# A change to a kernel

A Trainium2 kernel in raw Bass. Each change is traced through the code before it is run; then its result is given, and at the end why.

## The inputs

The reference program's inputs, by name, type and shape:

~~~text
x: float32 [8, 256, 128]
ctx_1024: float32 [8, 256, 128]
L0_attn_W_dkv: float32 [128, 32]
L0_attn_W_uk: float32 [32, 512]
L0_attn_W_uv: float32 [32, 512]
L0_attn_W_dq: float32 [128, 64]
L0_attn_W_uq: float32 [64, 512]
L0_attn_W_qr: float32 [64, 256]
L0_attn_W_kr: float32 [128, 32]
L0_attn_W_out: float32 [512, 128]
L0_attn_idx_wq: float32 [128, 256]
L0_attn_idx_wk: float32 [128, 64]
L0_attn_idx_w: float32 [4]
L0_attn_raw_delta: float32 [16]
L0_ffn_gate_w: float32 [8, 128]
L0_ffn_w1: float32 [8, 128, 512]
L0_ffn_b1: float32 [8, 512]
L0_ffn_w2: float32 [8, 512, 128]
L0_ffn_b2: float32 [8, 128]
~~~

## The kernel

This version passes the check below. Parts that the changes do not touch are left out, as marked.

~~~python
from contextlib import ExitStack
import numpy as np
import concourse.bass as bass
from concourse import mybir
from concourse.mybir import EngineType
ALU = mybir.AluOpType
ACT = mybir.ActivationFunctionType
F32 = mybir.dt.float32
BF16 = mybir.dt.bfloat16
U32 = mybir.dt.uint32
F32R = mybir.dt.float32r
I32 = mybir.dt.int32
AX = mybir.AxisListType.X
NB, L, DM = 8, 256, 128
NH, CKV, DR, DH, CQ = 8, 32, 32, 64, 64
WIN, FAR = 64, 32
NIH = 4
RH, RD = 16, 8
NE, FF = 8, 512
TQ = 16
NT = L // TQ
T0 = WIN // TQ
SLOTS = TQ * FAR
SW = 96 + 4 * FAR
SCALE = (DH + DR) ** -0.5
EPS = 1e-5
TAKEN = -3.4e38
NS = 20
SCORES_AT = (5.5, 6, 7, 8, 9.5, 10.5, 11.5, 12.5)
LEAD_A, LEAD_C, LEAD_D = 2, 2, 4
FIRST_C = -4
def most_tiles(batches):
    return (2 * len(batches) * L + NE * 127) // 128
GROUPS = tuple((b, most_tiles(b)) for b in ((0,), (1, 2), (3, 4), (5, 6)))
DENSE = NB - 1
GROUP_OF = [next(g for g, (b, _) in enumerate(GROUPS) if n in b) for n in range(DENSE)]
FIRST_TILE = [sum(n for _, n in GROUPS[:g]) for g in range(len(GROUPS) + 1)]
TILES = FIRST_TILE[-1]
ALONE = 3
NX, NW, NO, NG = 4, 4, 3, 2
W2_AT, B2_AT = FF + FF // 128, 2 * FF + FF // 128
WB = B2_AT + DM
MOST = 16
TILE_SLOTS = (0, 2, 4, 5, 8, 10, 13, 15, 17)
LIST_SLOT, FIRST_SLOT = 2, 6
MEAN_LATE = 8
END_SLOTS = (0, 1, 2, 3, 7, 8, 9, 9.5, 10, 11, 11.5, 12, 13, 13.5, 14, 15, 15.5, 16, 17, 17.5, 18, 19)
def plan():
    at, free = {}, [(step, s) for step in range(2, NB) for s in TILE_SLOTS] + [(NB, s) for s in END_SLOTS]
    for g, (batches, most) in enumerate(GROUPS):
        for k in range(-2, most + 1):
            here = next(p for p in free if p >= (batches[-1] + 2, FIRST_SLOT))
            free.remove(here)
            at[here] = (g, k)
    ends = {g: here for here, (g, k) in at.items()}
    gather, first, second, third = {}, {}, {}, {}
    for n in range(DENSE):
        g = GROUP_OF[n]
        if g < ALONE:
            step, s = ends[g]
            s += 2 + 4 * (n - GROUPS[g][0][0])
            for table, late in ((gather, 0), (first, 3), (second, MEAN_LATE), (third, MEAN_LATE + 1)):
                table[step + (s + late) // NS, (s + late) % NS] = n
    return at, gather, first, second, third
TILE_AT, GATHER_AT, SUM_AT, MEAN_AT, NORM_AT = plan()
def constants():
    c = {}
    p = np.arange(128)
    c["ident"] = np.eye(128)
    c["key_no"] = np.stack([p, p % 64, 128 + p % 64], 1)
    def cut(t, n):
        s = np.arange(n)[None, :]
        return np.where(s <= t - WIN, 3e38, np.where(s > t, -1e30 * (1 + s / 256.0), -3e38))
    c["cut_a"] = cut(64 + p[:, None], 128)
    c["cut_b"] = cut(192 + p[:64, None], 192)
    half = DR // 2
    theta = 1.0 / 10000.0 ** (2.0 * np.arange(half) / DR)
    t = p[:, None] + 128 * np.arange(2)[None, :]
    pos = np.stack([t, t + np.maximum(0, t - (WIN - 1)), t], 1)
    ang = pos[..., None] * theta
    fac = np.array([SCALE, SCALE, 1.0])[None, :, None, None]
    two = lambda a, b: np.stack([a, b], 3).reshape(128, -1)
    co, si = np.cos(ang) * fac, np.sin(ang) * fac
    c["cos2"], c["sin2"] = two(co, co), two(si, si)
    c["ssin2"], c["scos2"] = two(-si, si), two(-co, co)
    rank = WIN + np.arange(FAR)
    ar = theta[np.arange(32) % half][:, None] * rank[None, :]
    sg = np.where(np.arange(32) < half, -1.0, 1.0)[:, None]
    z = np.zeros((32, FAR))
    c["rank_a"] = np.concatenate([z, np.cos(ar), sg * np.sin(ar), z])
    c["rank_b"] = np.concatenate([z, -np.sin(ar), sg * np.cos(ar), z])
    gam = 1.0 - np.exp(np.linspace(np.log(1 / 32.0), np.log(1 / 512.0), RH))
    base = (np.arange(0, RD, 2) + 0.4 * RD) / (1.4 * RD)
    inv = 1.0 / 10000.0 ** (np.arange(RD // 2) / (RD // 2))
    scale = base[None, None, :] ** (t[..., None] / 512.0)
    an = t[..., None] * inv
    dec = gam[None, :] ** p[:, None]
    def table(f, sc, d):
        x = np.repeat(f(an) * sc, 2, axis=-1)[:, :, None, :] * d[:, None, :, None]
        return x.reshape(128, 2, 128)
    sign = np.tile([-1.0, 1.0], 64)
    for n, sc, d in (("q", scale, dec), ("k", 1 / scale, 1 / dec)):
        c["cos_" + n] = table(np.cos, sc, d).reshape(128, 256)
        c["sin_" + n] = (table(np.sin, sc, d) * sign).reshape(128, 256)
    c["causal"] = (p[None, :] >= p[:, None]) * 1.0
    hd = p // RD
    c["carry"] = (hd[:, None] == hd[None, :]) * (gam[hd] ** 128)[:, None]
    c["variant"] = ((p[:, None] % 32) // RD == np.arange(4)[None, :]) * 1.0
    q = p // NH
    for par in range(2):
        r = np.arange(96)[None, :]
        near = (r > 16 * par + q[:, None]) & (r <= 16 * par + 64 + q[:, None])
        far = np.arange(128)[None, :] // FAR == q[:, None] % 4
        c[f"hide{par}"] = np.where(np.concatenate([near, far], 1), 0, -1e30)
    c["expert_no"] = np.tile(np.arange(8.0), (128, 1))
    c["before"] = (p[:, None] < p[None, :]) * 1.0
    c["tile_row"] = np.tile(np.repeat(np.arange(MOST) * 1.0, NE), (128, 1))
    c["nothing"] = np.zeros((128, NE))
    for size in sorted({len(b) for b, _ in GROUPS}):
        c[f"row_start{size}"] = np.tile(np.arange(size * L // 128) * 128.0, (128, NE))
    return c
class Sig:
    def __init__(self, sem, per, lead=0):
        self.sem, self.per, self.lead = sem, per, lead
    def at(self, n, k):
        return (n + self.lead) * self.per + k
class Own:
    def __init__(self, eng, sig):
        self.eng, self.sig, self.n, self.k = eng, sig, 0, 0
    def batch(self, s, n):
        self.n = n
        if s < 0:
            assert self.k in (0, self.sig.per), (self.sig.sem.name, self.k, self.sig.per)
            self.k = 0
    def did(self, ins):
        ins.then_inc(self.sig.sem, 1)
        self.k += 1
        return self.k
    def wait(self, k):
        self.eng.wait_ge(self.sig.sem, self.sig.at(self.n, k))
def four(nc, engine, row, j, top):
    return nc.values_load_multi_w_load_instructions(
        row[0:1, j:j + 4], engines=(engine,), min_val=0, max_val=top)[1]
class Inst:
    def __init__(self, n, par, half):
        self.n, self.par, self.half = n, par, half
        self.first, self.last = (isinstance(n, int) and n == k for k in (0, NB - 1))
C_USES = (("keys0", "A"), ("keys1", "A"), ("state", "V"), ("out", "V"), ("query_dims", "A"), ("queries0", "A"),
          ("scores0", "V"), ("scores1", "V"), ("scores2", "V"), ("scores3", "V"), ("queries1", "A"),
          ("scores4", "V"), ("scores5", "V"), ("scores6", "V"), ("scores7", "V"), ("retained", "V"), ("tokens", "A"))
C_AT = {name: k for k, (name, _) in enumerate(C_USES)}
C_BY = "".join(by for _, by in C_USES)
def build(nc, io, out):
    ctx = ExitStack()
    with ctx:
        sb = lambda name, shape, dt=F32: ctx.enter_context(nc.sbuf_tensor(name, shape, dt))
        pb = lambda name: ctx.enter_context(nc.psum_tensor(name, [128, 512], F32))
        def sig(name, per, lead=0):
            return Sig(ctx.enter_context(nc.semaphore(name)), per, lead)
        con = constants()
        cat, parts = {}, []
        at = 0
# ... lines 163 to 169 left out
        xs_dram = [nc.dram_tensor(f"sorted_tokens{g}", [128 * n, DM], F32, kind="Internal").ap() for g, (_, n) in enumerate(GROUPS)]
        ys_dram = [nc.dram_tensor(f"expert_rows{g}", [128 * n, DM], F32, kind="Internal").ap() for g, (_, n) in enumerate(GROUPS)]
        slots_dram = nc.dram_tensor("far_slots", [2, (L - WIN) * FAR], BF16, kind="Internal").ap()
        cst = sb("cst", [128, at])
        C = lambda name, rows=128: cst[0:rows, cat[name][0]:cat[name][1]]
# ... lines 175 to 231 left out
        lnv = sb("lnv", [128, 6, 2])
        rqn = sb("rqn", [128, 2, DM])
        r1, r2, rkn = (sb(n, [128, 2, DM]) for n in ("r1", "r2", "rkn"))
        rks, rqs = sb("rks", [128, 2, 4, 4, 32]), sb("rqs", [128, 2, 4, 4, 32])
        kS, qV = sb("kS", [128, 2, 4, 128], F32R), sb("qV", [128, 4, 4, 128], F32R)
        qT = sb("qT", [128, 128])
        st = sb("st", [128, 128])
        cnm = sb("cnm", [128, 2, 4, DM])
        rT = sb("rT", [128, L])
        lg, ex, pr8 = (sb(n, [128, 2, NE]) for n in ("lg", "ex", "pr8"))
        mx2 = sb("mx2", [128, 3, 2])
        v8, i8, f8 = sb("v8", [128, NB, 2, 8]), sb("i8", [128, 2, 8], U32), sb("f8", [128, 2, 8])
        hm, hot = sb("hm", [128, 2, 2, 2, NE]), sb("hot", [128, 2, NE], BF16)
        before, ones = sb("before", [128, 128], BF16), sb("ones", [128, 128], BF16)
        taken, place = sb("taken", [128, NE]), sb("place", [128, 2, 2, NE])
        qq, qs, slot = sb("qq", [128, 4, NE]), sb("qs", [128, 4]), sb("slot", [128, NB, 4], U32)
        most = max(NE * len(b) * L // 128 for b, _ in GROUPS)
        flag, upto, row0 = sb("flag", [128, most]), sb("upto", [128, most]), sb("row0", [128, NE])
        past, owner = sb("past", [1, MOST, NE]), sb("owner", [1, MOST])
        lrow = sb("lrow", [1, len(GROUPS), MOST], I32)
        x2T = sb("x2T", [128, L])
        acc = sb("acc", [128, 2, 2, DM])
        zt = acc[:, :, :, :].rearrange("p n t d -> p (n t d)")
        xs, xt = sb("xs", [128, NX, DM]), sb("xt", [128, 2, 128])
        wt, ht = sb("wt", [128, NW, WB]), sb("ht", [128, 2, 4, 128])
        hs = qall[:, 1 - DENSE % 2, :].rearrange("p (u f c) -> p u f c", u=2, f=4)
        accd, gg = xr[:, 1 - DENSE % 2, :, :], sb("gg", [128, 2, NE])
        ot, gb = sb("ot", [128, NO, DM]), sb("gb", [128, NG, 4, DM])
        fst, fmv, fln = sb("fst", [128, 2, 6]), sb("fmv", [128, 2, 2]), sb("fln", [128, 6, 2])
        bG, bS = pb("bG"), pb("bS")
        bM = pb("bM")
        TURNED, LATENT, WEIGHED = 0, 256, 384
        bW = [pb("bW0"), pb("bW1")]
        bC = pb("bC")
        bH = pb("bH")
        bR = pb("bR")
        d_weights, d_out_weights, d_delta, d_late, d_tables = (
            sig(n, 0) for n in ("d_weights", "d_out_weights", "d_delta", "d_late", "d_tables"))
# ... lines 270 to 313 left out
        r_lg, r_ex, r_m, r_place = (sig(n, 1, 1) for n in ("r_lg", "r_ex", "r_m", "r_place"))
# ... lines 315 to 329 left out
        def tile_no(g, k):
            return FIRST_TILE[g] + k
        def first_bank(g, t):
            return bH if g < ALONE else (bH, bG)[t % 2]
# ... lines 334 to 336 left out
                def batch(k):
                    n = step + k
                    return Inst(n, n % 2, n // 2) if 0 <= n < NB else None
                for s in range(NS):
                    def run(f, at_, k, lead, low=0):
                        for own, i in ((at_ + lead, batch(k)), (at_ + lead - NS, batch(k + 1))):
                            if i is not None and own >= low:
                                if own == low:
                                    f(low - 1, i)
                                f(own, i)
                    def part(q):
                        if (step, s) in TILE_AT:
                            tile(*TILE_AT[step, s], q)
# ... lines 350 to 392 left out
        def _(sp):
            for s_ in d_put + d_out:
                sp.sem_inc(s_.sem, s_.per * s_.lead)
            def load(group, count, pairs):
                for dst, src in pairs:
                    sp.dma_start(dst, src).then_inc(group.sem, 16)
                assert 16 * len(pairs) == count
# ... lines 400 to 421 left out
            def stage_a(s, i):
# ... lines 423 to 426 left out
                if s == 13:
# ... lines 428 to 434 left out
                    sp.wait_ge(o_ready.sem, o_ready.at(i.n - 1, 6))
                    sp.dma_start(sidx[:, :], row.rearrange("(o n) -> o n", o=1).broadcast_to([128, (L - WIN) * FAR])).then_inc(d_idx[i.par].sem, 16)
            def stage_b(s, i):
                if s == 2:
                    sp.wait_ge(c_av.sem, c_av.at(i.n - 2, 2))
                    sp.dma_start(xr[:, i.par, :, :], io["x"][i.n].rearrange("(t p) d -> p t d", p=128)).then_inc(d_cx[i.par].sem, 16)
                    sp.dma_start(cn[:, i.par, :, :], io["ctx"][i.n].rearrange("(t p) d -> p t d", p=128)).then_inc(d_cx[i.par].sem, 16)
                if s == 3 and i.first:
                    sp.wait_ge(s_zero.sem, 4)
                    for g, (_, n) in enumerate(GROUPS):
                        for r in range(0, n, 4):
                            m = min(4, n - r)
                            sp.dma_start(xs_dram[g][128 * r:128 * (r + m), :].rearrange("(p r) d -> p (r d)", p=128),
                                         zt[:, 0:128 * m]).then_inc(d_clear.sem, 16)
            def stage_c(s, i):
                pass
            def stage_d(s, i):
                pass
            experts = {}
            def load_rows(g, k):
                t = tile_no(g, k)
                if t >= NX:
                    sp.wait_ge(t_flip.sem, t_flip.at(t - NX, 1))
                sp.dma_start(xs[:, t % NX, :], xs_dram[g][128 * k:128 * k + 128, :]).then_inc(d_xs[t % NX].sem, 16)
            def load_weights(g, k):
                t = tile_no(g, k)
                if k % 4 == 0:
                    for m, v in enumerate(four(nc, EngineType.SP, lrow[:, g, :], k, NE - 1)):
                        experts[g, k + m] = v
                if t >= NW:
                    sp.wait_ge(t_out.sem, t_out.at(t - NW, 1))
                sp.dma_start(wt[:, t % NW, :], io["experts"][bass.ds(experts[g, k], 1), :, :].rearrange("o p c -> p (o c)")).then_inc(d_wt[t % NW].sem, 16)
            def load_expert(e):
                t = TILES + e
                if e < NW:
                    sp.wait_ge(t_out.sem, t_out.at(t - NW, 1))
                else:
                    sp.wait_ge(e_out.sem, e_out.at(e - NW, 1))
                sp.dma_start(wt[:, t % NW, :], io["experts"][e]).then_inc(d_wt[t % NW].sem, 16)
            def store(g, k):
                t = tile_no(g, k)
                sp.wait_ge(t_out.sem, t_out.at(t, 1))
                sp.dma_start(ys_dram[g][128 * k:128 * k + 128, :], ot[:, t % NO, :]).then_inc(d_ys[t % NO].sem, 16)
            def tile_list(g):
                sp.wait_ge(l_row.sem, l_row.at(g, 1))
                for k in range(NW - 1):
                    load_weights(g, k)
                sp.wait_ge(d_sent.sem, d_sent.at(GROUPS[g][0][-1], 64))
                for k in range(NX):
                    load_rows(g, k)
            def tile(g, k, q):
                n = GROUPS[g][1]
                if q == 0:
                    if k >= 0 and k + NW - 1 < n:
                        load_weights(g, k + NW - 1)
                    elif g == ALONE and k + NW - 1 >= n:
                        load_expert(k + NW - 1 - n)
                    if k >= 0 and k + NX < n:
                        load_rows(g, k + NX)
                    if 0 <= k - 1 < n:
                        store(g, k - 1)
            def collect(n):
                pass
            def summed(n):
                pass
            def means(n):
                pass
            def normed(n):
                sp.wait_ge(f_ln.sem, f_ln.at(n, 2))
                sp.dma_start(out[n].rearrange("(t p) d -> p t d", p=128), acc[:, n % 2, :, :]).then_inc(d_out[n % 2].sem, 16)
            def dense(e):
                if 0 < e and e + NW - 1 < NE:
                    load_expert(e + NW - 1)
            def dense_end():
                sp.wait_ge(e_ln.sem, e_ln.at(0, 2))
                sp.dma_start(out[DENSE].rearrange("(t p) d -> p t d", p=128), accd[:, :, :]).then_inc(d_out[DENSE % 2].sem, 16)
            program(stage_a, stage_b, stage_c, stage_d, tile_list, tile, collect, summed, means, normed, dense, dense_end)
            for s_ in d_out:
                sp.wait_ge(s_.sem, s_.at(NB // 2 - 1, 16))
        @block.gpsimd
        def _(pool):
# ... lines 516 to 523 left out
            TT = nc.gpsimd.tensor_tensor
# ... lines 525 to 527 left out
            def stage_a(s, i):
# ... lines 529 to 565 left out
                if s == 11:
# ... lines 567 to 569 left out
                    pool.wait_ge(g_top.sem, g_top.at(i.n, 1))
                    TT(krest[:, :], table, ktop[:, :], ALU.subtract).then_inc(g_spl.sem, 1)
                    pool.wait_ge(g_spl.sem, g_spl.at(i.n, 1))
                    two = lambda ap: ap.rearrange("p (t c) -> p t c", t=2)
# ... lines 574 to 580 left out
            def stage_b(s, i):
                pass
            def rotate(dst, src, cos, sin, t1, t2, done):
                cs, sn = (C(n).rearrange("p (t c) -> p t c", t=2) for n in (cos, sin))
                pairs = lambda ap: ap.rearrange("p t (c e) -> p t c e", e=2)
                oc.did(TT(t1[:, :, :], src, cs, ALU.mult))
                oc_last = None
                TT(pairs(t2[:, :, :])[:, :, :, 0], pairs(src)[:, :, :, 1], pairs(sn)[:, :, :, 0], ALU.mult)
                oc_last = oc.did(TT(pairs(t2[:, :, :])[:, :, :, 1], pairs(src)[:, :, :, 0], pairs(sn)[:, :, :, 1], ALU.mult))
                oc.wait(oc_last)
                TT(dst, t1[:, :, :], t2[:, :, :], ALU.add).then_inc(done.sem, 1)
# ... lines 592 to 609 left out
            def stage_d(s, i):
                pass
# ... lines 612 to 624 left out
            def tile_list(g):
                if g == 0:
                    pool.wait_ge(d_clear.sem, CLEARED)
                for n in GROUPS[g][0]:
                    pool.wait_ge(l_slot.sem, l_slot.at(n, 1))
                    pool.wait_ge(c_x2.sem, c_x2.at(n, 1))
                    for k in range(2):
                        for t in range(2):
                            nc.gpsimd.indirect_dma_start(
                                xs_dram[g][:, :], bass.IndirectOffsetOnAxis(ap=slot[:, n, 2 * k + t:2 * k + t + 1], axis=0),
                                x2[:, n, t, :], None).then_inc(d_sent.sem, 16)
            def tile(g, k, q):
                pass
            os_ = Own(pool, own_gf)
            def summed(n):
                p = n % 2
                pool.wait_ge(d_g[n % NG].sem, d_g[n % NG].at(n // NG, 64))
                pool.wait_ge(d_out[p].sem, d_out[p].at(n // 2 - 1, 16))
                os_.batch(-1, n)
                a = acc[:, p, :, :]
                rows = gb[:, n % NG, :, :].rearrange("p (r t) d -> p r t d", r=2)
                gates = v8[:, n, :, 0:2].rearrange("p t (r o) -> p r t o", o=1).broadcast_to([128, 2, 2, DM])
                os_.wait(os_.did(TT(rows, rows, gates, ALU.mult)))
                os_.wait(os_.did(TT(a, rows[:, 0, :, :], rows[:, 1, :, :], ALU.add)))
                TT(a, a, x2[:, n, :, :], ALU.add).then_inc(f_sum.sem, 1)
            def means(n):
                pass
            def normed(n):
                p = n % 2
                pool.wait_ge(f_root.sem, f_root.at(n, 1))
                for t in range(2):
                    nc.gpsimd.tensor_scalar(acc[:, p, t, :], acc[:, p, t, :], fmv[:, t, 0:1], fln[:, 5, t:t + 1],
                                            ALU.subtract, ALU.mult).then_inc(f_ln.sem, 1)
            def dense(e):
                pass
            def dense_end():
                pass
# ... lines 662 to 664 left out
        def _(pe):
            for s_ in (a_full, g_full, s_full, m_full, c_full, c_av, r_full):
                pe.sem_inc(s_.sem, s_.per * s_.lead)
            MM = nc.tensor.matmul
            ident = C("ident")
            def flip(dst, src, n, lo=0):
                return MM(dst, src, ident[lo:lo + n, lo:lo + n], is_transpose=True, start=True, stop=True)
# ... lines 672 to 700 left out
            def emptied_r():
                if "retained" in held:
                    pe.wait_ge(c_ret.sem, c_ret.at(*held["retained"]))
                if "logits" in held:
                    pe.wait_ge(r_lg.sem, r_lg.at(held["logits"], 1))
                if "counts" in held:
                    pe.wait_ge(r_place.sem, r_place.at(held["counts"], 1))
                if "flip" in held:
                    pe.wait_ge(t_xt.sem, t_xt.at(held["flip"], 1))
                if "second" in held:
                    pe.wait_ge(t_out.sem, t_out.at(held["second"], 1))
                held.clear()
            def stage_a(s, i):
                p = i.par
                def bank(u):
                    if u >= 2:
                        pe.wait_ge(a_free.sem, a_free.at(i.n, u - 1))
                    else:
                        pe.wait_ge(a_free.sem, a_free.at(i.n - 1, 14 + u))
                    return bW[(u + p) % 2]
# ... lines 721 to 775 left out
                if s in (12, 12.5, 14, 14.5):
                    t = (int(s) - 12) // 2
                    pe.wait_ge(g_q.sem, g_q.at(i.n, t + 1))
                    for hg in [int(2 * s) % 2]:
# ... lines 780 to 782 left out
                        full(last)
            def gather(i, tile):
                p, g = i.par, tile - T0
                if tile % 2 == 0:
# ... lines 787 to 820 left out
            def far_latents(i, tile):
                g = tile - T0
                for c in range(4):
                    o = LATENT + 32 * c
                    flip(bM[:, o:o + 32], gs[0:32, g % 2, 128 * c:128 * c + 128], 32)
            def turn(i, tile):
                pe.wait_ge(s_nrm.sem, s_nrm.at(i.n, tile + 1))
                w = ppn[:, tile % 2, :]
                if tile < T0:
                    return flip(bM[0:96, 0:128], w[:, 0:96], 128)
                flip(bM[:, 0:128], w[:, 0:128], 128)
                return flip(bM[:, 128:256], w[:, 96:SW], 128)
# ... lines 833 to 872 left out
                def emptied(use, n=i.n):
                    u = C_AT[use]
                    f = c_freeA if C_BY[u] == "A" else c_freeV
                    pe.wait_ge(f.sem, f.at(n, C_BY[:u + 1].count(C_BY[u])))
                def bank(use):
                    u = C_AT[use]
                    emptied(C_USES[u - 1][0], i.n if u >= 1 else i.n - 1)
                    return bC
# ... lines 881 to 942 left out
            def stage_d(s, i):
                if s == 0:
                    pe.wait_ge(c_freeA.sem, c_freeA.at(i.n, C_BY.count("A")))
                    emptied_r()
                    for t in range(2):
                        last = MM(bR[:, 8 * t:8 * t + 8], x2T[:, 128 * t:128 * t + 128], gateT[:, :], start=True, stop=True)
                    last.then_inc(r_full.sem, 1)
                    held["logits"] = i.n
                if s == 2 and i.n != DENSE:
                    pe.wait_ge(r_m.sem, r_m.at(i.n, 1))
                    emptied_r()
                    MM(bR[:, 24:32], before[:, :], hot[:, 1, :], start=True, stop=False, skip_group_check=True)
                    MM(bR[:, 24:32], ones[:, :], hot[:, 0, :], start=False, stop=True, skip_group_check=True)
                    MM(bR[:, 16:24], before[:, :], hot[:, 0, :], start=True, stop=True, skip_group_check=True)
                    MM(bR[:, 32:40], ones[:, :], hot[:, 0, :], start=True, stop=False, skip_group_check=True)
                    MM(bR[:, 32:40], ones[:, :], hot[:, 1, :], start=False, stop=True, skip_group_check=True).then_inc(r_full.sem, 1)
                    held["counts"] = i.n
            def tile_list(g):
                pass
            def turn_rows(g, k):
# ... lines 963 to 973 left out
                flip(w, xs[:, t % NX, :], 128).then_inc(t_flip.sem, 1)
            def first(g, k):
                t = tile_no(g, k)
                pe.wait_ge(t_xt.sem, t_xt.at(t, 1))
                pe.wait_ge(d_wt[t % NW].sem, d_wt[t % NW].at(t // NW, 16))
                if t >= 1:
                    pe.wait_ge(t_h.sem, t_h.at(t - 1 if g < ALONE or t - 1 < FIRST_TILE[ALONE] else t - 2, 1))
                w = first_bank(g, t)
                for f in range(4):
                    last = MM(w[:, 128 * f:128 * f + 128], wt[:, t % NW, 128 * f:128 * f + 128], xt[:, t % 2, :],
                              start=True, stop=True)
                last.then_inc(t_first.sem, 1)
            def second(g, k):
                t = tile_no(g, k)
                pe.wait_ge(t_h.sem, t_h.at(t, 1))
# ... lines 989 to 1000 left out
            def tile(g, k, q):
                n = GROUPS[g][1]
                if g < ALONE:
                    if q == 0 and 0 <= k < n:
                        second(g, k)
                    if q == 0 and k + 2 < n:
                        turn_rows(g, k + 2)
                    if q == 1 and 0 <= k + 1 < n:
                        first(g, k + 1)
                else:
                    if q == 0 and 0 <= k + 1 < n:
                        first(g, k + 1)
                    if q == 0 and k + 2 < n:
                        turn_rows(g, k + 2)
                    if q == 1 and 0 <= k < n:
                        second(g, k)
# ... lines 1017 to 1043 left out
            def dense_end():
                pass
            def collect(n):
                pass
            def summed(n):
                pass
            def means(n):
                pass
            def normed(n):
                pass
            program(stage_a, stage_b, stage_c, stage_d, tile_list, tile, collect, summed, means, normed, dense, dense_end)
        @block.scalar
        def _(act):
            for s_ in (a_free, a_soft, own_aa, s_exp, m_out, c_freeA, c_ret, ln_rs, own_ac, r_ex, own_ad, f_rs):
                act.sem_inc(s_.sem, s_.per * s_.lead)
            AC = nc.scalar.activation
# ... lines 1060 to 1066 left out
            def empty(k, pairs):
                act.wait_ge(w_full.sem, k)
                for dst, src in pairs:
                    last = copy(dst, src)
                last.then_inc(w_free.sem, 1)
# ... lines 1072 to 1086 left out
            def stage_a(s, i):
                p = i.par
                full = lambda u: act.wait_ge(a_full.sem, a_full.at(i.n, u + 1))
                free = lambda ins: ins.then_inc(a_free.sem, 1)
                ring = lambda u: bW[(u + p) % 2]
                oa.batch(s, i.n)
# ... lines 1093 to 1177 left out
            def rsqrt_start(i, k):
                act.wait_ge(ln_st.sem, ln_st.at(i.n, k))
                m = oc.did(AC(lnv[:, 1, :], lnv[:, 0, :], ACT.Ln))
                oc.wait(m)
                AC(lnv[:, 2, :], lnv[:, 1, :], ACT.Exp, scale=-0.5).then_inc(ln_rs.sem, 1)
            def stage_c(s, i):
                full = lambda use: act.wait_ge(c_full.sem, c_full.at(i.n, C_AT[use] + 1))
                free = lambda ins: ins.then_inc(c_freeA.sem, 1)
                oc.batch(-1 if s < FIRST_C else 0, i.n)
                if s == 1:
# ... lines 1188 to 1195 left out
                if s in (9, 14):
                    t = s // 14
                    act.wait_ge(c_av.sem, c_av.at(i.n, t + 1))
                    act.wait_ge(c_full.sem, c_full.at(i.n - 1, C_AT["retained"] + 1))
                    copy(rT[:, 128 * t:128 * t + 128], bR[:, 256 + 128 * t:384 + 128 * t]).then_inc(c_ret.sem, 1)
                if s in (4.5, 9):
                    full("queries0" if s == 4.5 else "queries1")
# ... lines 1203 to 1213 left out
            def stage_d(s, i):
                if s == 0:
                    act.wait_ge(r_lg.sem, r_lg.at(i.n, 1))
                    AC(ex[:, :, :], lg[:, :, :], ACT.Exp).then_inc(r_ex.sem, 1)
            def tile_list(g):
                pass
            def tile(g, k, q):
                if q == (1 if g < ALONE else 0) and 0 <= k + 1 < GROUPS[g][1]:
                    t = tile_no(g, k + 1)
                    act.wait_ge(t_first.sem, t_first.at(t, 1))
                    if t >= 2:
                        act.wait_ge(t_second.sem, t_second.at(t - 2, 1))
                    w = first_bank(g, t)
                    for f in range(4):
                        last = AC(ht[:, t % 2, f, :], w[:, 128 * f:128 * f + 128], ACT.Relu,
                                  bias=wt[:, t % NW, FF + f:FF + f + 1])
                    last.then_inc(t_h.sem, 1)
            def collect(n):
                pass
            def summed(n):
                pass
            def means(n):
                act.wait_ge(f_st.sem, f_st.at(n, 1))
                od.batch(-1, n)
                od.wait(od.did(AC(fln[:, 1, :], fln[:, 0, :], ACT.Ln)))
                AC(fln[:, 2, :], fln[:, 1, :], ACT.Exp, scale=-0.5).then_inc(f_rs.sem, 1)
            def normed(n):
                pass
            def dense(e):
                if e < NE:
                    if e >= 2:
                        act.wait_ge(e_second.sem, e_second.at(e - 2, 1))
                    t = TILES + e
                    for half in range(2):
                        act.wait_ge(e_first.sem, e_first.at(e, half + 1))
                        w = (bH, bG)[half]
                        for f in range(2):
                            b = FF + 2 * half + f
                            last = AC(hs[:, e % 2, 2 * half + f, :], w[:, 256 * f:256 * f + 256], ACT.Relu, bias=wt[:, t % NW, b:b + 1])
                        last.then_inc(e_h.sem, 1)
            def dense_end():
                means(DENSE)
# ... lines 1256 to 1258 left out
        def _(dve):
# ... lines 1260 to 1262 left out
            TT, TS, STT = nc.vector.tensor_tensor, nc.vector.tensor_scalar, nc.vector.scalar_tensor_tensor
            prep = Own(dve, s_prep)
            def link(ins):
                prep.wait(prep.did(ins))
# ... lines 1267 to 1272 left out
            link(TS(dl[:, 2, :], dl[:, 2, :], 3.1415925, -3.1415925, ALU.min, ALU.max))
            TS(dl[:, 3, :], dl[:, 1, :], -np.pi, None, ALU.mult).then_inc(s_dl.sem, 1)
            dve.wait_ge(s_sin.sem, 3)
            link(TT(dl[:, 1, :], dl[:, 5, :], dl[:, 5, :], ALU.mult))
# ... lines 1277 to 1296 left out
            nc.vector.tensor_copy(before[:, :], C("before"))
# ... lines 1298 to 1301 left out
            def settled():
                dve.sem_inc(s_pass.sem, 1)
            flat = lambda ap: ap.rearrange("p t c -> p (t c)")
            twice = lambda x: x[:, :, :].rearrange("p t (g o d) -> p (t g) o d", g=4, o=1).broadcast_to([128, 8, 2, 32])
            def split(top, rest, x, done, first):
                mask = high[:, 0:1].rearrange("p (a b c) -> p a b c", a=1, b=1) if len(x.shape) == 4 else high[:, 0:1]
                TT(top.bitcast(U32), x.bitcast(U32), mask.broadcast_to(list(x.shape)), ALU.bitwise_and).then_inc(done.sem, 1)
                dve.wait_ge(done.sem, first)
                TT(rest, x, top, ALU.subtract).then_inc(done.sem, 1)
            def weighted(raw, dst, cut, n):
                k = ov.did(TS(dst, raw[:, 0, :], idxw[0:n, 0:1], None, ALU.mult))
                for h in range(1, NIH):
                    ov.wait(k)
                    k = ov.did(STT(dst, raw[:, h, :], idxw[0:n, h:h + 1], dst, ALU.mult, ALU.add))
                ov.wait(k)
                ov.did(TT(dst, dst, cut, ALU.min))
# ... lines 1318 to 1402 left out
            def moments(own, y, stats, m, ln, done):
                for t in range(2):
                    k = own.did(nc.vector.bn_stats(stats[:, t, :], y[:, t, :]))
                own.wait(k)
                settled()
                for t in range(2):
                    k = own.did(nc.vector.bn_aggr(m[:, t, :], stats[:, t, :]))
                own.wait(k)
                TS(ln[:, 0, :], m[:, :, 1], EPS, None, ALU.add).then_inc(done.sem, 1)
            def root(own, ln, done):
                own.wait(own.did(STT(ln[:, 3, :], ln[:, 2, :], -0.5, ln[:, 0, :], ALU.mult, ALU.mult)))
                own.wait(own.did(TT(ln[:, 4, :], ln[:, 3, :], ln[:, 2, :], ALU.mult)))
                STT(ln[:, 5, :], ln[:, 4, :], 1.5, ln[:, 2, :], ALU.add, ALU.mult).then_inc(done.sem, 1)
            def normalise(own, i, k, x, y, m, ln, done):
                root(own, ln, ln_root)
                dve.wait_ge(ln_root.sem, ln_root.at(i.n, k))
                own.did(TS(x[:, 0, :], y[:, 0, :], m[:, 0, 0:1], ln[:, 5, 0:1], ALU.subtract, ALU.mult))
                TS(x[:, 1, :], y[:, 1, :], m[:, 1, 0:1], ln[:, 5, 1:2], ALU.subtract, ALU.mult).then_inc(done.sem, 1)
            def stage_c(s, i):
                p = i.par
                full = lambda use: dve.wait_ge(c_full.sem, c_full.at(i.n, C_AT[use] + 1))
                free = lambda ins: ins.then_inc(c_freeV.sem, 1)
                freed = lambda use: dve.wait_ge(c_freeV.sem, c_freeV.at(i.n, C_BY[:C_AT[use] + 1].count("V")))
                two = lambda ap: ap.rearrange("p (t c) -> p t c", t=2)
# ... lines 1427 to 1461 left out
                if s == 15.5:
                    dve.wait_ge(ln_rs.sem, ln_rs.at(i.n, 2))
                    normalise(oc, i, 2, x2[:, i.n, :, :], y, mv, lnv, c_x2)
            od, of = Own(dve, own_vd), Own(dve, own_vf)
            def over_experts(r):
                return mx2[:, r, :].rearrange("p (t o) -> p t o", o=1).broadcast_to([128, 2, NE])
            def router(i):
                dve.wait_ge(r_ex.sem, r_ex.at(i.n, 1))
                k = od.did(nc.vector.tensor_reduce(mx2[:, 1, :], ex[:, :, :], AX, ALU.add))
                od.wait(k)
                k = od.did(nc.vector.reciprocal(mx2[:, 2, :], mx2[:, 1, :]))
                od.wait(k)
                k = od.did(TT(pr8[:, :, :], ex[:, :, :], over_experts(2), ALU.mult))
                for t in range(2):
                    od.wait(k)
                    settled()
                    m = od.did(nc.vector.max(v8[:, i.n, t, :], pr8[:, t, :]))
                for t in range(2):
                    od.wait(m)
                    settled()
                    k = od.did(nc.vector.max_index(i8[:, t, :], v8[:, i.n, t, :], pr8[:, t, :]))
                od.wait(k)
                k = od.did(nc.vector.tensor_copy(f8[:, :, :], i8[:, :, :]))
                od.wait(k)
                if i.n == DENSE:
                    gates(i, k)
                    return
                for r in range(2):
                    k = od.did(TT(hm[:, i.par, r, :, :], C("expert_no").rearrange("p (o e) -> p o e", o=1).broadcast_to([128, 2, NE]),
                                  f8[:, :, r:r + 1].broadcast_to([128, 2, NE]), ALU.is_equal))
                od.wait(k)
                TT(hot[:, :, :], hm[:, i.par, 0, :, :], hm[:, i.par, 1, :, :], ALU.add).then_inc(r_m.sem, 1)
            oe = Own(dve, own_ve)
            def gates(i, k):
                for r in range(2):
                    k = oe.did(TT(hm[:, i.par, r, :, :], C("expert_no").rearrange("p (o e) -> p o e", o=1).broadcast_to([128, 2, NE]),
                                  f8[:, :, r:r + 1].broadcast_to([128, 2, NE]), ALU.is_equal))
                oe.wait(k)
                for t in range(2):
                    k = oe.did(TS(gg[:, t, :], hm[:, i.par, 0, t, :], v8[:, i.n, t, 0:1], None, ALU.mult))
                oe.wait(k)
                for t in range(2):
                    last = STT(gg[:, t, :], hm[:, i.par, 1, t, :], v8[:, i.n, t, 1:2], gg[:, t, :], ALU.mult, ALU.add)
                last.then_inc(r_gate.sem, 1)
            def stage_d(s, i):
                p = i.par
                od.batch(s, i.n)
                if s == 0:
                    dve.wait_ge(r_full.sem, r_full.at(i.n, 1))
                    k = od.did(nc.vector.tensor_reduce(mx2[:, 0, :], bR[:, 0:16].rearrange("p (t e) -> p t e", t=2), AX, ALU.max))
                    od.wait(k)
                    TT(lg[:, :, :], bR[:, 0:16].rearrange("p (t e) -> p t e", t=2), over_experts(0), ALU.subtract).then_inc(r_lg.sem, 1)
                if s == 1:
                    router(i)
                if s == 3 and i.n != DENSE:
                    dve.wait_ge(r_full.sem, r_full.at(i.n, 2))
                    since = C("nothing") if i.n == GROUPS[GROUP_OF[i.n]][0][0] else taken[:, :]
                    k = od.did(TT(place[:, p, :, :], bR[:, 16:32].rearrange("p (t e) -> p t e", t=2),
                                  since.rearrange("p (o e) -> p o e", o=1).broadcast_to([128, 2, NE]), ALU.add))
                    od.wait(k)
                    TT(taken[:, :], bR[:, 32:40], since, ALU.add).then_inc(r_place.sem, 1)
            ol, os_ = Own(dve, own_vl), Own(dve, own_vs)
            def tile_list(g):
                ol.batch(-1, g)
                batches = GROUPS[g][0]
                dve.wait_ge(r_place.sem, r_place.at(batches[-1], 1))
                n = NE * len(batches) * L // 128
                each = lambda ap: ap.rearrange("p (e r) -> p e r", e=NE)
                k = ol.did(TT(each(flag[:, 0:n]), taken[:, :].rearrange("p (e o) -> p e o", o=1).broadcast_to([128, NE, n // NE]),
                              each(C(f"row_start{len(batches)}")), ALU.is_gt))
                ol.wait(k)
                k = ol.did(nc.vector.tensor_tensor_scan(upto[:, 0:n], flag[:, 0:n], flag[:, 0:n], 0.0, ALU.add, ALU.max))
                ol.wait(k)
                ends = each(upto[:, 0:n])[:, :, n // NE - 1]
                k = ol.did(TS(row0[:, 1:NE], ends[:, 0:NE - 1], 128.0, None, ALU.mult))
                ol.wait(k)
                for b in batches:
                    os_.batch(-1, b)
                    base = row0[:, :].rearrange("p (o e) -> p o e", o=1).broadcast_to([128, 2, NE])
                    k = os_.did(TT(place[:, b % 2, :, :], place[:, b % 2, :, :], base, ALU.add))
                    os_.wait(k)
                    k = os_.did(TT(qq[:, :, :].rearrange("p (r t) e -> p r (t e)", r=2),
                                   hm[:, b % 2, :, :, :].rearrange("p r t e -> p r (t e)"),
                                   place[:, b % 2, :, :].rearrange("p (o t) e -> p o (t e)", o=1).broadcast_to([128, 2, 2 * NE]), ALU.mult))
                    os_.wait(k)
                    k = os_.did(nc.vector.tensor_reduce(qs[:, :], qq[:, :, :], AX, ALU.add))
                    os_.wait(k)
                    nc.vector.tensor_copy(slot[:, b, :], qs[:, :]).then_inc(l_slot.sem, 1)
                    dve.wait_ge(l_slot.sem, l_slot.at(b, 1))
                ends_row = each(upto[0:1, 0:n])[:, :, n // NE - 1:n // NE].rearrange("p e o -> p o e")
                k = ol.did(TT(past[:, :, :], ends_row.broadcast_to([1, MOST, NE]),
                              C("tile_row", 1).rearrange("p (t e) -> p t e", e=NE), ALU.is_le))
                ol.wait(k)
                k = ol.did(nc.vector.tensor_reduce(owner[:, :], past[:, :, :], AX, ALU.add))
                ol.wait(k)
                TS(lrow[:, g, :], owner[:, :], NE - 1.0, None, ALU.min).then_inc(l_row.sem, 1)
            def tile(g, k, q):
                n = GROUPS[g][1]
                if q == 1 and k >= -2 and k + 2 < n:
                    t = tile_no(g, k + 2)
                    dve.wait_ge(t_flip.sem, t_flip.at(t, 1))
                    if t >= 2:
                        dve.wait_ge(t_first.sem, t_first.at(t - 2, 1))
                    w = bR[:, 128:256] if g < ALONE else (bS, bM)[t % 2][:, 0:128]
                    nc.vector.tensor_copy(xt[:, t % 2, :], w).then_inc(t_xt.sem, 1)
                if q == 1 and 0 <= k < n:
                    t = tile_no(g, k)
                    dve.wait_ge(t_second.sem, t_second.at(t, 1))
                    if t >= NO:
                        dve.wait_ge(d_ys[t % NO].sem, d_ys[t % NO].at(t // NO - 1, 16))
                    w = (bR if g < ALONE else bW[t % 2])[:, 0:128]
                    TT(ot[:, t % NO, :], w, wt[:, t % NW, B2_AT:], ALU.add).then_inc(t_out.sem, 1)
            def collect(n):
                pass
            def summed(n):
                pass
            def means(n):
                if n >= 1:
                    dve.wait_ge(f_ln.sem, f_ln.at(n - 1, 2))
                dve.wait_ge(f_sum.sem, f_sum.at(n, 1))
                summed_rows(n, acc[:, n % 2, :, :])
            def summed_rows(n, rows):
                of.batch(-1, n)
                moments(of, rows, fst, fmv, fln, f_st)
            def normed(n):
                dve.wait_ge(f_rs.sem, f_rs.at(n, 1))
                root(of, fln, f_root)
            def dense(e):
                if e == 0:
                    dve.wait_ge(r_gate.sem, r_gate.at(0, 1))
                if e < NE:
                    t = TILES + e
                    dve.wait_ge(d_wt[t % NW].sem, d_wt[t % NW].at(t // NW, 16))
                    for r in range(2):
                        before_ = x2[:, DENSE, r, :] if e == 0 else accd[:, r, :]
                        k = oe.did(STT(accd[:, r, :], wt[:, t % NW, B2_AT:], gg[:, r, e:e + 1], before_, ALU.mult, ALU.add))
                    oe.wait(k)
                if e >= 1:
                    u = e - 1
                    dve.wait_ge(e_second.sem, e_second.at(u, 1))
                    for r in range(2):
                        k = oe.did(STT(accd[:, r, :], bW[u % 2][:, 128 * r:128 * r + 128], gg[:, r, u:u + 1], accd[:, r, :], ALU.mult, ALU.add))
                    oe.wait(k)
                    dve.sem_inc(e_out.sem, 1)
            def dense_end():
                dve.wait_ge(f_ln.sem, f_ln.at(DENSE - 1, 2))
                summed_rows(DENSE, accd[:, :, :])
                dve.wait_ge(f_rs.sem, f_rs.at(DENSE, 1))
                root(of, fln, f_root)
                dve.wait_ge(f_root.sem, f_root.at(DENSE, 1))
                for r in range(2):
                    TS(accd[:, r, :], accd[:, r, :], fmv[:, r, 0:1], fln[:, 5, r:r + 1], ALU.subtract, ALU.mult).then_inc(e_ln.sem, 1)
            program(stage_a, stage_b, stage_c, stage_d, tile_list, tile, collect, summed, means, normed, dense, dense_end)
            assert ov.k == own_va.per and oc.k == own_vc.per, (ov.k, oc.k)
WEIGHTS, OUT_WEIGHTS, DELTA, LATE, TABLES = 16 * 6, 16 * 2, 16 * 2, 16 * 5, 16 * 2
CLEARED = 16 * sum((n + 3) // 4 for _, n in GROUPS)
_INS = ["x", "ctx_1024"] + ["L0_attn_" + n for n in (
    "W_dkv", "W_uk", "W_uv", "W_dq", "W_uq", "W_qr", "W_kr", "W_out", "idx_wq", "idx_wk", "idx_w", "raw_delta",
)] + ["L0_ffn_gate_w"]
def kernel(**inputs):
# ... lines 1622 to 1625 left out
    for name in _INS:
# ... lines 1627 to 1629 left out
        io[short] = nc.dram_tensor("in_" + name, a.shape, mybir.dt.from_np(a.dtype), kind="ExternalInput").ap()
# ... lines 1631 to 1636 left out
    io["experts"] = nc.dram_tensor("in_experts", packed.shape, F32, kind="ExternalInput").ap()
    out = nc.dram_tensor("out", (NB, L, DM), F32, kind="ExternalOutput").ap()
# ... lines 1639 to 1642 left out
~~~

## The check

Each version is built for the chip and then run in the instruction-level simulator with its race detector on. The run must end, and the outputs must be finite and agree with the reference within bounds. A version can fail by a data race, a semaphore race, a deadlock, NaN or inf, wrong values, a read of memory that it has not written, or a refusal by the build. The simulator fills memory that was never written with NaN and refuses most reads of bytes that still belong to an earlier tile.

## Change 1, to the kernel above

~~~diff
--- before.py
+++ after.py
@@ -31,22 +31,23 @@
 FIRST_C = -4
 def most_tiles(batches):
     return (2 * len(batches) * L + NE * 127) // 128
-GROUPS = tuple((b, most_tiles(b)) for b in ((0,), (1, 2), (3, 4), (5, 6)))
+GROUPS = tuple((b, most_tiles(b)) for b in ((0, 1), (2, 3, 4), (5, 6)))
 DENSE = NB - 1
+PART_OF = [n - next(b for b, _ in GROUPS if n in b)[0] for n in range(DENSE)] + [2]
 GROUP_OF = [next(g for g, (b, _) in enumerate(GROUPS) if n in b) for n in range(DENSE)]
 FIRST_TILE = [sum(n for _, n in GROUPS[:g]) for g in range(len(GROUPS) + 1)]
 TILES = FIRST_TILE[-1]
-ALONE = 3
+ALONE = 2
 NX, NW, NO, NG = 4, 4, 3, 2
 W2_AT, B2_AT = FF + FF // 128, 2 * FF + FF // 128
 WB = B2_AT + DM
-MOST = 16
+MOST = 20
 TILE_SLOTS = (0, 2, 4, 5, 8, 10, 13, 15, 17)
+FULL_SLOTS = (0, 2, 4, 5, 8, 9, 10, 11, 13, 15, 17)
 LIST_SLOT, FIRST_SLOT = 2, 6
-MEAN_LATE = 8
 END_SLOTS = (0, 1, 2, 3, 7, 8, 9, 9.5, 10, 11, 11.5, 12, 13, 13.5, 14, 15, 15.5, 16, 17, 17.5, 18, 19)
 def plan():
-    at, free = {}, [(step, s) for step in range(2, NB) for s in TILE_SLOTS] + [(NB, s) for s in END_SLOTS]
+    at, free = {}, [(step, s) for step in range(3, NB) for s in (TILE_SLOTS if step < 6 else FULL_SLOTS)] + [(NB, s) for s in END_SLOTS]
     for g, (batches, most) in enumerate(GROUPS):
         for k in range(-2, most + 1):
             here = next(p for p in free if p >= (batches[-1] + 2, FIRST_SLOT))
@@ -58,9 +59,12 @@
         g = GROUP_OF[n]
         if g < ALONE:
             step, s = ends[g]
-            s += 2 + 4 * (n - GROUPS[g][0][0])
-            for table, late in ((gather, 0), (first, 3), (second, MEAN_LATE), (third, MEAN_LATE + 1)):
-                table[step + (s + late) // NS, (s + late) % NS] = n
+            s += 2 + (4 if step < NB else 3) * (n - GROUPS[g][0][0])
+            mean = NS * step + s + 5
+            if step < NB and not 4 <= mean % NS < 16:
+                mean += 8
+            for table, here in ((gather, NS * step + s), (first, NS * step + s + 3), (second, mean), (third, mean + 1)):
+                table[here // NS, here % NS] = n
     return at, gather, first, second, third
 TILE_AT, GATHER_AT, SUM_AT, MEAN_AT, NORM_AT = plan()
 def constants():
@@ -114,10 +118,10 @@
         c[f"hide{par}"] = np.where(np.concatenate([near, far], 1), 0, -1e30)
     c["expert_no"] = np.tile(np.arange(8.0), (128, 1))
     c["before"] = (p[:, None] < p[None, :]) * 1.0
-    c["tile_row"] = np.tile(np.repeat(np.arange(MOST) * 1.0, NE), (128, 1))
+    c["tile_row"] = np.tile(np.arange(MOST) * 1.0, (128, 1))
     c["nothing"] = np.zeros((128, NE))
     for size in sorted({len(b) for b, _ in GROUPS}):
-        c[f"row_start{size}"] = np.tile(np.arange(size * L // 128) * 128.0, (128, NE))
+        c[f"row_start{size}"] = np.tile(np.arange(size * L // 128) * 128.0, (128, 1))
     return c
 class Sig:
     def __init__(self, sem, per, lead=0):
@@ -241,9 +245,9 @@
         lg, ex, pr8 = (sb(n, [128, 2, NE]) for n in ("lg", "ex", "pr8"))
         mx2 = sb("mx2", [128, 3, 2])
         v8, i8, f8 = sb("v8", [128, NB, 2, 8]), sb("i8", [128, 2, 8], U32), sb("f8", [128, 2, 8])
-        hm, hot = sb("hm", [128, 2, 2, 2, NE]), sb("hot", [128, 2, NE], BF16)
+        hm, hot = sb("hm", [128, 3, 2, 2, NE]), sb("hot", [128, 2, NE], BF16)
         before, ones = sb("before", [128, 128], BF16), sb("ones", [128, 128], BF16)
-        taken, place = sb("taken", [128, NE]), sb("place", [128, 2, 2, NE])
+        taken, place = sb("taken", [128, NE]), sb("place", [128, 3, 2, NE])
         qq, qs, slot = sb("qq", [128, 4, NE]), sb("qs", [128, 4]), sb("slot", [128, NB, 4], U32)
         most = max(NE * len(b) * L // 128 for b, _ in GROUPS)
         flag, upto, row0 = sb("flag", [128, most]), sb("upto", [128, most]), sb("row0", [128, NE])
@@ -1487,21 +1491,21 @@
                     gates(i, k)
                     return
                 for r in range(2):
-                    k = od.did(TT(hm[:, i.par, r, :, :], C("expert_no").rearrange("p (o e) -> p o e", o=1).broadcast_to([128, 2, NE]),
+                    k = od.did(TT(hm[:, PART_OF[i.n], r, :, :], C("expert_no").rearrange("p (o e) -> p o e", o=1).broadcast_to([128, 2, NE]),
                                   f8[:, :, r:r + 1].broadcast_to([128, 2, NE]), ALU.is_equal))
                 od.wait(k)
-                TT(hot[:, :, :], hm[:, i.par, 0, :, :], hm[:, i.par, 1, :, :], ALU.add).then_inc(r_m.sem, 1)
+                TT(hot[:, :, :], hm[:, PART_OF[i.n], 0, :, :], hm[:, PART_OF[i.n], 1, :, :], ALU.add).then_inc(r_m.sem, 1)
             oe = Own(dve, own_ve)
             def gates(i, k):
                 for r in range(2):
-                    k = oe.did(TT(hm[:, i.par, r, :, :], C("expert_no").rearrange("p (o e) -> p o e", o=1).broadcast_to([128, 2, NE]),
+                    k = oe.did(TT(hm[:, PART_OF[i.n], r, :, :], C("expert_no").rearrange("p (o e) -> p o e", o=1).broadcast_to([128, 2, NE]),
                                   f8[:, :, r:r + 1].broadcast_to([128, 2, NE]), ALU.is_equal))
                 oe.wait(k)
                 for t in range(2):
-                    k = oe.did(TS(gg[:, t, :], hm[:, i.par, 0, t, :], v8[:, i.n, t, 0:1], None, ALU.mult))
+                    k = oe.did(TS(gg[:, t, :], hm[:, PART_OF[i.n], 0, t, :], v8[:, i.n, t, 0:1], None, ALU.mult))
                 oe.wait(k)
                 for t in range(2):
-                    last = STT(gg[:, t, :], hm[:, i.par, 1, t, :], v8[:, i.n, t, 1:2], gg[:, t, :], ALU.mult, ALU.add)
+                    last = STT(gg[:, t, :], hm[:, PART_OF[i.n], 1, t, :], v8[:, i.n, t, 1:2], gg[:, t, :], ALU.mult, ALU.add)
                 last.then_inc(r_gate.sem, 1)
             def stage_d(s, i):
                 p = i.par
@@ -1516,7 +1520,7 @@
                 if s == 3 and i.n != DENSE:
                     dve.wait_ge(r_full.sem, r_full.at(i.n, 2))
                     since = C("nothing") if i.n == GROUPS[GROUP_OF[i.n]][0][0] else taken[:, :]
-                    k = od.did(TT(place[:, p, :, :], bR[:, 16:32].rearrange("p (t e) -> p t e", t=2),
+                    k = od.did(TT(place[:, PART_OF[i.n], :, :], bR[:, 16:32].rearrange("p (t e) -> p t e", t=2),
                                   since.rearrange("p (o e) -> p o e", o=1).broadcast_to([128, 2, NE]), ALU.add))
                     od.wait(k)
                     TT(taken[:, :], bR[:, 32:40], since, ALU.add).then_inc(r_place.sem, 1)
@@ -1528,7 +1532,7 @@
                 n = NE * len(batches) * L // 128
                 each = lambda ap: ap.rearrange("p (e r) -> p e r", e=NE)
                 k = ol.did(TT(each(flag[:, 0:n]), taken[:, :].rearrange("p (e o) -> p e o", o=1).broadcast_to([128, NE, n // NE]),
-                              each(C(f"row_start{len(batches)}")), ALU.is_gt))
+                              C(f"row_start{len(batches)}").rearrange("p (o r) -> p o r", o=1).broadcast_to([128, NE, n // NE]), ALU.is_gt))
                 ol.wait(k)
                 k = ol.did(nc.vector.tensor_tensor_scan(upto[:, 0:n], flag[:, 0:n], flag[:, 0:n], 0.0, ALU.add, ALU.max))
                 ol.wait(k)
@@ -1538,11 +1542,11 @@
                 for b in batches:
                     os_.batch(-1, b)
                     base = row0[:, :].rearrange("p (o e) -> p o e", o=1).broadcast_to([128, 2, NE])
-                    k = os_.did(TT(place[:, b % 2, :, :], place[:, b % 2, :, :], base, ALU.add))
+                    k = os_.did(TT(place[:, PART_OF[b], :, :], place[:, PART_OF[b], :, :], base, ALU.add))
                     os_.wait(k)
                     k = os_.did(TT(qq[:, :, :].rearrange("p (r t) e -> p r (t e)", r=2),
-                                   hm[:, b % 2, :, :, :].rearrange("p r t e -> p r (t e)"),
-                                   place[:, b % 2, :, :].rearrange("p (o t) e -> p o (t e)", o=1).broadcast_to([128, 2, 2 * NE]), ALU.mult))
+                                   hm[:, PART_OF[b], :, :, :].rearrange("p r t e -> p r (t e)"),
+                                   place[:, PART_OF[b], :, :].rearrange("p (o t) e -> p o (t e)", o=1).broadcast_to([128, 2, 2 * NE]), ALU.mult))
                     os_.wait(k)
                     k = os_.did(nc.vector.tensor_reduce(qs[:, :], qq[:, :, :], AX, ALU.add))
                     os_.wait(k)
@@ -1550,7 +1554,7 @@
                     dve.wait_ge(l_slot.sem, l_slot.at(b, 1))
                 ends_row = each(upto[0:1, 0:n])[:, :, n // NE - 1:n // NE].rearrange("p e o -> p o e")
                 k = ol.did(TT(past[:, :, :], ends_row.broadcast_to([1, MOST, NE]),
-                              C("tile_row", 1).rearrange("p (t e) -> p t e", e=NE), ALU.is_le))
+                              C("tile_row", 1).rearrange("p (t o) -> p t o", o=1).broadcast_to([1, MOST, NE]), ALU.is_le))
                 ol.wait(k)
                 k = ol.did(nc.vector.tensor_reduce(owner[:, :], past[:, :, :], AX, ALU.add))
                 ol.wait(k)
~~~

### Trace

1. The hunks in order.
- Constants: three groups (0,1), (2,3,4), (5,6); new `PART_OF`; `ALONE` 2; `MOST` 20; `FULL_SLOTS` from step 6; `MEAN_LATE` removed.
- `plan`: new placement of gather, sum, mean and norm.
- Tables: `tile_row` becomes [128, 20], `row_start{size}` one row of starts.
- `hm` and `place` get 3 parts.
- `router`, `gates`, `stage_d` index by `PART_OF`.
- `tile_list`: broadcast views of the two tables, and `PART_OF[b]` in place of `b % 2`.

2. Tile counts. `most_tiles` gives 2040//128 = 15, 2552//128 = 19, and 15. `FIRST_TILE` = [0, 15, 34, 49], `TILES` = 49. Do the DRAM tensors hold every slot? They are sized from the same counts, and 8 experts with 127 padding rows each bound the tiles at 15 and 19, so scatter rows stay inside.

3. `MOST`. `four` reads `k:k+4` when `k % 4 == 0`. For group 1 the last k is 18, so the last read is 16:20. `lrow` is [1, 3, 20] and `TS(lrow[:, g, :], owner[:, :], ...)` writes all 20. In bounds and written, behind `l_row`.

4. `plan` by hand. Group 0 needs 18 entries from (3,6): step 3 gives 8,10,13,15,17; step 4 nine; step 5 gives 0,2,4,5. End (5,5). Group 1 needs 22 from (6,6): step 6 gives seven (8,9,10,11,13,15,17), step 7 eleven, step 8 gives 0,1,2,3. End (8,3). Group 2 needs 18 from (8,6): `END_SLOTS` from 7 to 19 are exactly 18. `next` never runs out.

5. Late work. n=0: gather (5,7), sum (5,10), mean (5,12), norm (5,13). n=1: gather (5,11), sum (5,14); mean would be 116, 16 in its step, so 124: (6,4), norm (6,5). n=2: 5, 8, 10, 11 of step 8. n=3: 8, 11, 13, 14. n=4: 11, 14, 16, 17. No table key repeats. `means(n)` waits `f_ln.at(n - 1, 2)`: norm 2 at 11 is before mean 3 at 13, norm 3 at 14 before mean 4 at 16. No wait points forward.

6. Can `acc` be overwritten early? `summed(4)` at (8,14) waits `d_out[0].at(1, 16)`, from the store in `normed(2)` at (8,11). `summed(3)` uses parity 1 and waits for batch 1's store. The DMA's completion increment is what frees it. `gb[:, 0]` is reused by gather 4 at slot 11 after sum 2 was issued at 8; the guard in `collect` on the Pool queue is left out.

7. Parts. `PART_OF` = 0,1,0,1,2,0,1,2. Is a part overwritten before its list is made? Batch 2 reuses part 0, which `tile_list(0)` reads. The call site is left out; `LIST_SLOT` 2 with the `batches[-1] + 2` rule suggests (3,2). Both are Vector instructions, and the list closes its reads with `os_.wait(k)` and `dve.wait_ge(l_slot.sem, ...)`. Batch 5's overwrite of part 0 comes after list 1 in the same way, and `gates` for batch 7 takes part 2, last read for batch 4. In the old code `% 2` would collide for three batches; three parts remove that.

8. Views. `row_start3` is [128, 6] seen as [128, 8, 6]; `n // NE` = 48/8 = 6; `taken` broadcasts to the same shape. One expert gets at most 768 tokens, six starts 0..640, so nothing is cut off. `tile_row` is [1, 20, 1] broadcast to [1, 20, 8], equal to `past`. Zero steps lie in free dims and both inputs are SBUF from the same first partition. `flag` and `upto` hold 48 columns. The values equal the former repeated tables.

9. Space. `hm` +128 bytes, `place` +64, `flag` and `upto` +128, `past` +128, `lrow` and `owner` 0 net; the constants lose 108 + 38 floats, 584 bytes. The sum shrinks.

10. Clearing. 15, 19, 15 give 4+5+4 = 13 DMAs; `CLEARED` is 16·13 by the same formula. For 19 the last has m = 3, inside `zt`'s 512 columns. `summed(0)` writes `acc` after Pool has passed `d_clear`.

11. Rings at the join of groups 1 and 2. `tile_list(2)` at (8,2) loads weights t=34..36 after `t_out` 30..32; tile 32 is k=17 at (8,1). Rows t=34..37 wait `t_flip` 30..33; tile 33 was turned at k=16, (8,0). All are earlier work. Near the end k=12..15 call `load_expert(0..3)`, which wait `t_out` 45..48; k=15 waits for tile 48, computed at k=14.

12. Bank parity has changed: `TILES` was 56, now 49, and the first alone tile was 41, now 34. `first(2,0)` writes `bH` (34 even) after `t_h.at(33,1)`, covering the last reader of `bH`. t=35 writes `bG` and waits `t_h` 33; t=36 waits `t_h` 34. Within the group each bank waits for its own last reader. `turn_rows` now starts in `bS` instead of `bM`; its waits are left out.

13. Handover to the dense expert phase. Tile 48 uses `bH` and `bW[0]`, where tile 55 used `bG` and `bW[1]`. Can dense expert 0 write `bH` while Scalar reads? `second(2,14)` has waited `t_h.at(48,1)`, which closes `bH` if `dense(0)` follows it. The second product into `bW[0]` needs Vector to have passed `t_out` 48. That wait is left out; a wait on tile `TILES - 2` alone would no longer cover it. This stays a risk, not a finding.

14. New slots 9 and 11 in steps 6 and 7 put `bR` work between the attention pieces. Overwriting is closed by `emptied_r`, which waits on `c_ret`, `r_lg`, `r_place`, `t_xt` or `t_out` of each holder. Could it deadlock? Scalar copies the retained half at own slots 9 and 14, which with `LEAD_C` = 2 would be slots 7 and 12. If TensorE wrote the second half before its slot 11 tile, it would wait on a copy that Scalar issues after that tile's ReLU. The write's slot in `stage_c` is left out; the last scores are at own 12.5, so a product at own 14 is plausible, and that is after slot 11. No printed line makes the cycle.

15. Weighing. Tile counts, list rows, parts, views, rings and late slots close. Open are the unseen guards touched by the parity change and slot 11. The riskiest new access is the reuse of `hm` and `place` parts by batch 5, closed by Vector program order with `dve.wait_ge(l_slot.sem, l_slot.at(b, 1))`. The forecast is a pass; a hang at slot 11 or a race at the dense handover would be the likeliest failure.

Verdict before the run: it passes the check (chance of passing: 76 in 100).

### Result

The version passed the check. It also gave the right result on a Trainium2 chip.

## Why change 1 passed

A near version deadlocked:

~~~text
DeadlockException: Deadlock detected!
simulate(): machine quiescent with 7 timeline(s) still parked — deadlock:
  Core 0: DVE waits for PL, PL waits for DVE.
  Core 0: DVE is stuck at I-13235 (EventSemaphore, just before kernel.py:1407): f_ln (Sem176) is 8 and must be >= 10. PL I-2082 (TensorScalarPtr, kernel.py:658) would add 1, but comes 16 instructions after I-2056, where PL is stuck; 3 more instructions would add to it.
  Core 0: PL is stuck at I-2056 (RegisterMove, just before kernel.py:624): f_st (Sem172) is 5 and must be >= 6. DVE I-13243 (TensorScalarPtr, kernel.py:1413) would add 1, but comes 6 instructions after I-13235, where DVE is stuck; 2 more instructions would add to it.
[cut]
~~~

From that version to this one:

~~~diff
--- before.py
+++ after.py
@@ -46,5 +46,4 @@
 FULL_SLOTS = (0, 2, 4, 5, 8, 9, 10, 11, 13, 15, 17)
 LIST_SLOT, FIRST_SLOT = 2, 6
-MEAN_LATE = 8
 END_SLOTS = (0, 1, 2, 3, 7, 8, 9, 9.5, 10, 11, 11.5, 12, 13, 13.5, 14, 15, 15.5, 16, 17, 17.5, 18, 19)
 def plan():
@@ -61,7 +60,10 @@
         if g < ALONE:
             step, s = ends[g]
-            s += 2 + 4 * (n - GROUPS[g][0][0])
-            for table, late in ((gather, 0), (first, 3), (second, MEAN_LATE), (third, MEAN_LATE + 1)):
-                table[step + (s + late) // NS, (s + late) % NS] = n
+            s += 2 + (4 if step < NB else 3) * (n - GROUPS[g][0][0])
+            mean = NS * step + s + 5
+            if step < NB and not 4 <= mean % NS < 16:
+                mean += 8
+            for table, here in ((gather, NS * step + s), (first, NS * step + s + 3), (second, mean), (third, mean + 1)):
+                table[here // NS, here % NS] = n
     return at, gather, first, second, third
 TILE_AT, GATHER_AT, SUM_AT, MEAN_AT, NORM_AT = plan()
~~~

The weakest place is the late work of batch 4. Group 1 now holds three batches and ends at (8,3). The near version's `s += 2 + 4 * (...)` gives batch 4 slot 13, and `MEAN_LATE` 8 puts its mean at 21, that is (9,1), with the norm at (9,2). The tile plan stops at step `NB` = 8. `program` is left out, but the counters fit keys that are never visited.

If `f_ln` has lead 0, its 8 means batches 0 to 3. Only four increments remain, two each for batches 5 and 6, so batch 4's pair is absent. DVE's demand for 10 is then `f_ln.at(n - 1, 2)` in the mean of batch 5. Three `f_st` increments remain, for batches 5, 6 and 7; with lead 1, the 5 is batches 0 to 3, and Pool wants batch 4's. Pool's wait is on a left-out line, likely in `collect` for batch 6. Each queue therefore waits for work behind the other's wait.

The passing `(4 if step < NB else 3)` and `+ 5` give batch 4 gather 11, sum 14, mean 16 and norm 17, all in step 8. The rule comes from the code: every scheduled key must lie in a step that is run, since the waits count each batch. The chip run passed; the near version's chip run is not run.

The trace in hindsight. The forecast was right. Step 5 decided it: batch 4 at 11, 14, 16 and 17 of step 8, and norms before the next means (norm 2 at 11, mean 3 at 13; norm 3 at 14, mean 4 at 16). It did not state that keys past step 8 would be lost, which is the near version's fault. Step 6 on the `collect` guard, step 7 on the list's call site, step 12 on the `turn_rows` waits, step 13 on the dense handover and step 14 on the write's slot rested on left-out lines. The run settles the hang doubted at slot 11 and shows no race at the dense handover in the simulator. The chip's right result is one run, not a proof of order.

To carry over. When a group grows in a table-driven schedule, compute the last batch's keys after the carry into the next step and check that each lies in a step the program visits. Then check that every per-batch semaphore still gets its increments before the waits that count them.
